# A change to a kernel

A Trainium2 kernel in raw Bass. Each change is traced through the code before it is run; then its result is given, and at the end why.

## The inputs

From the reference program:

~~~python
kernel_name = 'mk_adaln_attn_ffn_d2_seqx_r8_f1a274'
~~~

The reference program's inputs, by name, type and shape:

~~~text
x: float32 [4, 256, 256]
fside_BxSxS_0: float32 [4, 256, 256]
cond_512: float32 [4, 64]
L0_cond_w: float32 [256]
L0_cond_u: float32 [256]
L0_attn_Wq: float32 [256, 256]
L0_attn_Wk: float32 [256, 256]
L0_attn_Wv: float32 [256, 256]
L0_attn_Wo: float32 [256, 256]
L0_cond2_w: float32 [256]
L0_cond2_u: float32 [256]
L0_ffn_w1: float32 [1024, 256]
L0_ffn_g1: float32 [256]
L0_ffn_w2: float32 [1024, 256]
L0_ffn_g2: float32 [256]
L0_ffn_w3: float32 [256, 1024]
L0_ffn_g3: float32 [1024]
L1_cond_w: float32 [256]
L1_cond_u: float32 [256]
L1_attn_in_proj_w: float32 [1344, 256]
L1_attn_conv_w: float32 [768, 4]
L1_attn_conv_b: float32 [768]
L1_attn_dt_bias: float32 [64]
L1_attn_A_log: float32 [64]
L1_attn_D: float32 [64]
L1_attn_norm_w: float32 [512]
L1_attn_out_proj_w: float32 [256, 512]
L1_cond2_w: float32 [256]
L1_cond2_u: float32 [256]
L1_ffn_w_gate: float32 [8, 256]
L1_ffn_w1: float32 [8, 704, 256]
L1_ffn_w2: float32 [8, 256, 704]
L1_ffn_w3: float32 [8, 704, 256]
~~~

## The kernel

This version passes the check below. Parts that the changes do not touch are left out, as marked.

~~~python
import concourse.bass as bass
from concourse import mybir
from contextlib import ExitStack
from math import exp
P = 128
B, T, D = 4, 256, 256
N = B * T
CT = D // P
NT = N // P
HALF = 512
NCH = N // HALF
NH, HD = 16, 16
# ... lines 13 to 22 left out
NE, FF = 8, 704
UNIT = P // 2
NU = 2 * (N * 2 // P + NE // 2)
# ... lines 26 to 42 left out
def build(nc, a, arow, ypair, out):
    F = mybir.dt.float32
    BF = mybir.dt.bfloat16
# ... lines 46 to 50 left out
    with ExitStack() as ctx:
# ... lines 52 to 62 left out
        xT = sb("xT", [P, CT, N])
        A = sb("A", [P, CT, N])
        R = sb("R", [P, 4, NCH, CT * HALF])
# ... lines 66 to 75 left out
        iota = sb("iota", [P, NE])
# ... lines 77 to 90 left out
        wgate = sb("wgate", [P, CT, NE])
# ... lines 92 to 117 left out
        qT, kT = [by_half(13), R[:, 0].rearrange("p c (a n) -> p c a n", a=CT)], by_half(15)
# ... lines 119 to 123 left out
        pt_mid = [R[:, 3, c] for c in range(NCH)]
# ... lines 125 to 149 left out
        sg = R[:, 0:2].rearrange("p m c n -> p (m c n)").rearrange("p (i n) -> p i n", i=NT)
# ... lines 151 to 159 left out
        xw = [w.rearrange("p (c n) -> p c n", c=NC) for w in
              (arena[:, 16 * K + 512:18 * K + 512], R[:, 2].rearrange("p c n -> p (c n)"))]
# ... lines 162 to 180 left out
        xtok = A[:].rearrange("p a n -> p (a n)").rearrange("p (i n) -> p i n", i=NT)
# ... lines 182 to 190 left out
        hb = [R[:, 0].rearrange("p c n -> p (c n)")[:, 768 * i:768 * (i + 1)] for i in range(2)]
        spent_gate = R[:, 1].rearrange("p c n -> p (c n)")
        posoh = spent_gate[:, 0:512].bitcast(BF).rearrange("p (s i n) -> p s i n", s=2, i=NT)
# ... lines 194 to 198 left out
        again = sb("again", [P, 2 * NE])
        iop = sb("iop", [P, UNIT])
# ... lines 201 to 203 left out
        ub = sb("ub", [P, P], BF)
        oneb = sb("oneb", [P, P], BF)
        lg = sb("lg", [P, NT, NE])
        top = dmats[1][:, 512:512 + NT * NE].rearrange("p (i e) -> p i e", i=NT)
        tix = sb("tix", [P, NT, NE], U32)
        tixf = dmats[1][:, 576:576 + NT * NE].rearrange("p (i e) -> p i e", i=NT)
        oh = dmats[1][:, 384:384 + 2 * NT * NE].rearrange("p (s i e) -> p s i e", s=2, i=NT)
        mb = sb("mb", [P, NT, NE], BF)
        pick = dmats[1][:, 640:640 + 2 * NT * NE].rearrange("p (s i e) -> p s i e", s=2, i=NT)
        pick2 = dmats[1][:, 768:768 + 4 * NT * NE].rearrange("p (i l e) -> p i l e", i=2 * NT, l=2)
        rnk = sb("rnk", [P, 2, NT])
        pos = sb("pos", [P, 2, NT])
# ... lines 216 to 221 left out
        nunit = sb("nunit", [P, NE])
        fullodd, cum, etab = (sb(n, [P, 2, NE]) for n in ("fullodd", "cum", "etab"))
        ble = dmats[1][:, 0:FETCHES * 2 * NE].rearrange("p (b l e) -> p b l e", b=FETCHES, l=2)
# ... lines 225 to 231 left out
        PS = ctx.enter_context(nc.psum_tensor("PS", [P, 8, HALF], F))
        PSB = PS[:, :, :].rearrange("p b n -> p (b n)")
        def bank(i, n=HALF):
            return PS[:, i, 0:n]
# ... lines 236 to 243 left out
        NAMES = """dve_self act_self pool_self pe_cond act_cond dve_fmin act_euk dve_fc dve_den act_guess dve_R dve_scan
            act_wabs act_ek pe_wsum dve_winv act_tanh dve_tern act_exw act_atanh dve_ln act_sg dve_A pe_q pe_k pe_v
            act_q dve_k dve_v pe_sc dve_max act_exp pe_pt act_pt pe_z dve_zn pe_wo dve_x pe_at act_atok dve_xq pe_h
            act_sw dve_h act_ss3 pool_z3 dve_scale3 act_y3 dve_hq pe_hqt pe_o act_o pe_ot pe_gate act_gate pe_xbc
            act_cv dve_cv act_xc pe_dt dve_dtx act_sp2 dve_dt pe_tok dve_tok pool_stp pe_seg act_seg pool_m pe_yd
            pe_yo dve_hg act_opw pe_op pe_lg dve_mask pe_rank dve_tab pe_xtok act_xtok pe_xbt act_xbt act_si dve_hb
# ... lines 250 to 252 left out
        S = {n: sem(n) for n in NAMES}
        def chained(eng, own):
            count = {}
            def done(ins, name=own):
                count[name] = count.get(name, 0) + 1
                ins.then_inc(S[name], 1)
                eng.wait_ge(S[name], count[name])
# ... lines 260 to 264 left out
        def _(sp):
# ... lines 266 to 272 left out
            load(xT[:], a["xT"], "x")
            for w, n in enumerate(("w1T", "w2T", "w3T")):
                load(R[:, 1 + w].rearrange("p c n -> p (c n)"), a[n], "ffn")
# ... lines 276 to 281 left out
            for n, m in (("inproj", inproj), ("outproj", outproj), ("convw", convw), ("convb", convb), ("dtb", dtb),
                         ("alog", alog), ("dskip", dskip), ("normw", normw), ("wgate", wgate), ("gtf", gtf), ("lef", lef),
                         ("cmask", cmask)):
                load(m[:], a[n], "ssd")
            for n, m in (("uiota", uiota), ("within_of", within_of), ("again", again), ("iop", iop), ("pcol", pcol),
# ... lines 287 to 298 left out
            for n in range(FETCHES):
# ... lines 300 to 304 left out
                e = sp.value_load(tab[0:1, n:n + 1], min_val=0, max_val=NE - 1)
# ... lines 306 to 317 left out
        def _(pool):
# ... lines 319 to 328 left out
            def roots(c):
                t = slice(4 * c, 4 * c + 4)
                pool.wait_ge(S["dve_msq"], c + 1)
                pool.tensor_tensor(root[:, t], msq[:, t], half[:].broadcast_to([P, 4]), ALU.pow).then_inc(S["pool_root"], 1)
                done(pool.tensor_tensor(rms1[:, t], msq[:, t], mhalf[:].broadcast_to([P, 4]), ALU.pow))
            def out_scales(c):
                t, four = slice(4 * c, 4 * c + 4), [P, 4, 2]
                pool.wait_ge(S["dve_den"], 8 + c + 1)
                done(pool.tensor_tensor(oscale[:, t, :], den[:, t, :], rms1[:, t].unsqueeze(2).broadcast_to(four), ALU.mult))
                pool.tensor_tensor(oscale[:, t, :], oscale[:, t, :], wat[:, 0:2].unsqueeze(1).broadcast_to(four), ALU.mult)\
# ... lines 339 to 344 left out
            def roots3(p):
                t = slice(2 * p, 2 * p + 2)
                pool.wait_ge(S["act_ss3"], 2 * p + 2)
                done(pool.tensor_scalar(msq3[:, t], ss3[:, t], 1.0 / H, 1e-8, ALU.mult, ALU.add))
                pool.tensor_tensor(root3[:, t], msq3[:, t], half[:].broadcast_to([P, 2]), ALU.pow).then_inc(S["pool_root"], 1)
                done(pool.tensor_tensor(rms3[:, t], msq3[:, t], mhalf[:].broadcast_to([P, 2]), ALU.pow))
                done(pool.tensor_scalar(rms3[:, t], rms3[:, t], wat[:, 2:3], None, ALU.mult))
            def out_scales3(p):
                t = slice(2 * p, 2 * p + 2)
# ... lines 354 to 367 left out
            def steps(i):
                if i >= 2:
                    pool.wait_ge(S["pe_seg"], 4 * (i - 1))
                pool.tensor_tensor(stp[i % 2], dA[:, i, :].unsqueeze(2).broadcast_to([P, SH, Q]),
                                   step[:].unsqueeze(1).broadcast_to([P, SH, Q]), ALU.mult).then_inc(S["pool_stp"], 1)
            def masked_decay(i, half):
# ... lines 374 to 376 left out
                pool.tensor_tensor(part, part, gm[i % 2].unsqueeze(1).broadcast_to([P, 32, Q]), ALU.mult).then_inc(S["pool_m"], 1)
# ... lines 378 to 410 left out
        def _(act):
            done = chained(act, "act_self")
            sc = nc.scalar
            LN_EXP = "natural_log_exp_and_others"
            sc.preload_act_table(ACT.Sigmoid)
            act.wait_ge(S["pe_cond"], 1)
            sc.activation(tf[:], bank(7, B), ACT.Sigmoid).then_inc(S["act_cond"], 1)
            sc.preload_act_table_set(LN_EXP)
# ... lines 419 to 451 left out
            def bonus(i):
# ... lines 453 to 455 left out
                for ct in range(CT):
                    cols = slice(ct * HALF, (ct + 1) * HALF)
# ... lines 458 to 469 left out
            for w in range(3):
                done(sc.activation(A[:].rearrange("p a n -> p (a n)"), R[:, 1 + w].rearrange("p c n -> p (c n)"), ACT.Abs,
                                   accum_out=wabs[:, w:w + 1]), "act_wabs")
            def sigmoid_x(m, c):
                act.wait_ge(ld["x"], 16)
                if m:
                    act.wait_ge(S["dve_x"], [0, 4, X_ATT + 4, X_FFN + 4][m] + 4 * c)
                sc.activation(A[:, :, c * HALF:(c + 1) * HALF], xT[:, :, c * HALF:(c + 1) * HALF], ACT.Sigmoid)\
                    .then_inc(S["act_sg"], 1)
            sigmoid_x(0, 0)
            sigmoid_x(0, 1)
            act.wait_ge(S["dve_winv"], 1)
            for w in range(3):
                wv = R[:, 1 + w].rearrange("p c n -> p (c n)")
                sc.activation(wv, wv, ACT.Tanh, scale=winv[:, w:w + 1]).then_inc(S["act_tanh"], 1)
            sc.preload_act_table_set(LN_EXP)
# ... lines 486 to 532 left out
                if u:
                    pt_copy(u - 1)
                if u in (9, 10):
                    queries(1, u - 9, 5)
                if u % 2 and u >= 3:
                    turned_sums(u // 2 - 1)
                for n in PARTS[u]:
                    gate_part(n)
            sc.preload_act_table(ACT.Sigmoid)
            pt_copy(31)
            sigmoid_x(1, 0)
            turned_sums(15)
            sigmoid_x(1, 1)
            sc.preload_act_table(ACT.Silu)
# ... lines 547 to 552 stand in the diff
                    act.wait_ge(S["pe_h"], k + 1)
                    if k >= 2:
                        act.wait_ge(S["dve_h"], k - 1)
                    sc.activation(sw[k % 2], bank(2 * (k % 2)), ACT.Silu, scale=oscale[:, i, 0:1]).then_inc(S["act_sw"], 1)
            def squares(i):
                act.wait_ge(S["dve_h"], 2 * i + 2)
                done(sc.activation(sq3, hh[i % 2], ACT.Square, accum_out=ss3[:, i:i + 1]), "act_ss3")
            def scaled(i):
                act.wait_ge(S["dve_scale3"], i // 2 + 1)
                if i >= 2:
                    act.wait_ge(S["dve_hq"], i - 1)
                sc.activation(y3[i % 2], z3[i % 4], ACT.Identity, scale=iscale3[:, i:i + 1], bias=magic[:])\
                    .then_inc(S["act_y3"], 1)
            def out_rows(i):
# ... lines 567 to 572 left out
            for s in range(NT + 6):
# ... lines 574 to 579 left out
                if s == NT:
                    sc.preload_act_table(ACT.Sigmoid)
                if 0 <= s - 3 < NT:
                    scaled(s - 3)
                if s == 10:
                    sigmoid_x(2, 0)
            sigmoid_x(2, 1)
            act.wait_ge(ld["ssd"], 12 * 16)
            sc.preload_act_table_set(LN_EXP)
# ... lines 589 to 629 left out
            sc.preload_act_table_set(LN_EXP)
# ... lines 631 to 656 left out
            def inverse_root(i):
                act.wait_ge(S["pe_op"], i + 1)
                if i >= 2:
                    act.wait_ge(S["dve_x"], X_FFN + i - 1)
                done(sc.activation(rsb[i % 2], bank(3, P), ACT.Ln, scale=1.0 / DIN, bias=eps5[:]))
                sc.activation(rsb[i % 2], rsb[i % 2], ACT.Exp, scale=-0.5).then_inc(S["act_rs"], 1)
            for q in range(4):
                decays(0, q)
            by_chunk(0)
            for i in range(NT):
                state(i, 1)
                if i + 1 < NT:
                    decays(i + 1, 0)
                    decays(i + 1, 1)
                state(i, 2)
                state(i, 3)
                if i + 1 < NT:
                    decays(i + 1, 2)
                    decays(i + 1, 3)
                if i % 2 == 0:
# ... lines 677 to 688 stand in the diff
            def token_rows(c):
                act.wait_ge(S["pe_at"], c + 5)
                sc.activation(rows[:, 4 * c:4 * c + 4, :], PSB[:, (4 + 2 * c) * HALF:(6 + 2 * c) * HALF].rearrange("p (i n) -> p i n", i=4),
                              ACT.Copy).then_inc(S["act_atok"], 1)
            def token_x(c):
# ... lines 694 to 705 stand in the diff
            sc.activation(tokv[:].rearrange("p s i h v b -> p (s i h) v b")[:, :, 1, :], here[:].rearrange("p i (h b) -> p (i h) b", h=2),
                          ACT.Copy, scale=pcol[:]).then_inc(S["act_xtok"], 1)
            sc.preload_act_table(ACT.Silu)
            def turned_block(b):
                act.wait_ge(S["pe_xbt"], b + 1)
                if b >= 2:
                    act.wait_ge(S["pe_up"], 3 * (b - 1))
                sc.activation(xbT[b % 2].rearrange("p k n -> p (k n)"), bank(6, 256), ACT.Copy).then_inc(S["act_xbt"], 1)
            def silu_block(s):
                kind, u, w = STEPS[s][0], 3 * (s % 2), sl[s % 2]
                if s >= 2:
                    if STEPS[s - 2][0] == "whole":
                        act.wait_ge(S["dve_hb"], s - 1)
                    else:
                        act.wait_ge(S["pe_ht"], TURNED[s - 2])
                m = UNIT if kind == "one" else P
# ... lines 722 to 751 left out
        def _(dve):
# ... lines 753 to 761 left out
            done(v.tensor_tensor(dec[:], ew[:].unsqueeze(3).broadcast_to([P, 4, CT, B]),
                                 hf[:].unsqueeze(1).unsqueeze(1).broadcast_to([P, 4, CT, B]), ALU.mult), "dve_dec")
# ... lines 764 to 772 left out
            def inputs(c):
                bs = slice(c * B // NCH, (c + 1) * B // NCH)
                done(v.tensor_tensor(tiles(fc[:, c, :]), tiles(fT[:, c, :]),
                                     cb[:, bs].unsqueeze(1).unsqueeze(3).broadcast_to([P, CT, B // NCH, T]), ALU.mult))
                dve.wait_ge(S["act_ek"], c + 1)
                done(v.tensor_tensor(ekv[:, c, :], ek[:, c, :], fc[:, c, :], ALU.mult), "dve_fc")
            def gate_step(i, k):
# ... lines 780 to 801 left out
                if k == 6:
                    done(v.scalar_tensor_tensor(R[:, m, c, :], nf, -1.0, df, ALU.mult, ALU.mult), "dve_R")
            def gate(m, c):
                dve.wait_ge(S["act_sg"], 2 * m + c + 1)
                a_ = A[:, :, c * HALF:(c + 1) * HALF]
                done(v.tensor_tensor(a_, a_, R[:, m, c, :].rearrange("p (a n) -> p a n", a=CT), ALU.mult), "dve_A")
# ... lines 808 to 829 left out
            gate(0, 0)
# ... lines 831 to 833 left out
            def ternary(w):
                dve.wait_ge(S["act_tanh"], w + 1)
                done(v.tensor_scalar(wter[:, w, :], R[:, 1 + w].rearrange("p c n -> p (c n)"), MAGIC, MAGIC,
# ... lines 837 to 840 left out
            done(v.tensor_scalar(ub[:], negmask[:], 0.0, None, ALU.is_lt))
            done(v.tensor_copy(oneb[:], ones[:]))
# ... lines 843 to 846 left out
            def add_attention(i):
                dve.wait_ge(S["pe_wo"], i + 1)
                sl = xT[:, :, i * P:(i + 1) * P]
                done(v.tensor_tensor(sl, sl, PS[:, 7, 0:256].rearrange("p (a n) -> p a n", a=CT), ALU.add), "dve_x")
# ... lines 851 to 864 left out
            def gate_part(n):
# ... lines 866 to 868 left out
                if n == 3:
                    gate(0, 1)
# ... lines 871 to 894 left out
            def add_x(psum, mt, ch, name):
                sl = xT[:, mt, ch * HALF:(ch + 1) * HALF]
# ... lines 897 to 902 left out
            gate(1, 0)
            gate(1, 1)
# ... lines 905 to 912 left out
            def denominators(c):
                t = slice(4 * c, 4 * c + 4)
                dve.wait_ge(S["pool_root"], c + 1)
                done(v.scalar_tensor_tensor(den[:, t, :], root[:, t].unsqueeze(2).broadcast_to([P, 4, 2]), 1e-4, peak[:, t, :],
                                            ALU.mult, ALU.max), "dve_den")
                done(v.reciprocal(iden[:, t, :], den[:, t, :]), "dve_iden")
            def quantised(c):
                cols = slice(c * HALF, (c + 1) * HALF)
                dve.wait_ge(S["pe_rows"], c + 1)
                for l in range(2):
                    for ct in range(CT):
                        done(v.scalar_tensor_tensor(yq[l][:, ct, :], A[:, ct, cols], g127[:, ct, l:l + 1],
# ... lines 925 to 936 left out
            def add_tok(i):
                dve.wait_ge(S["pe_ot"], i + 1)
                sl = xT[:, :, i * P:(i + 1) * P]
                done(v.tensor_tensor(sl, sl, PS[:, 7, 0:256].rearrange("p (a n) -> p a n", a=2), ALU.add), "dve_x")
# ... lines 941 to 951 left out
            def scales3(p):
                t = slice(2 * p, 2 * p + 2)
# ... lines 954 to 968 left out
            for s in range(NT + 6):
# ... lines 970 to 981 left out
                if s == 11:
                    gate(2, 0)
            gate(2, 1)
# ... lines 985 to 989 left out
            done(v.tensor_tensor(dt, bank(0).rearrange("p (i h) -> p i h", i=NT),
                                 dtb[:].unsqueeze(1).broadcast_to([P, NT, SH]), ALU.add), "dve_dtx")
            dve.wait_ge(S["act_sp2"], 1)
            done(v.scalar_tensor_tensor(dt, dt, 0.0, ut.rearrange("p (i h) -> p i h", i=NT), ALU.max, ALU.add))
            done(v.tensor_tensor(dA, dt, anegb[:].unsqueeze(1).broadcast_to([P, NT, SH]), ALU.mult), "dve_dt")
# ... lines 995 to 1006 left out
            def per_head(w, m):
                return w.unsqueeze(2).broadcast_to([m, SH, SP_])
# ... lines 1009 to 1026 left out
            def gated(i):
# ... lines 1028 to 1033 left out
                done(v.tensor_tensor(u[:, :, 1:, :], yo[:, :, 1:, :],
                                     es[:, 1:, i, :].rearrange("p c h -> p h c").unsqueeze(3).broadcast_to(later), ALU.mult))
# ... lines 1036 to 1039 left out
                else:
                    full = [P, 16, NC, SP_]
                    done(v.tensor_tensor(vv4, chunked(bank(5)),
                                         est[:, :, i // 2, :].rearrange("p c h -> p h c").unsqueeze(3).broadcast_to(full), ALU.mult))
# ... lines 1044 to 1046 left out
            def add_out(i):
                dve.wait_ge(S["act_rs"], i + 1)
                t2 = t1.rearrange("p (a n) -> p a n", a=CT)
                done(v.tensor_tensor(t2, PS[:, 3, 256:512].rearrange("p (a n) -> p a n", a=CT),
                                     rsb[i % 2].unsqueeze(1).broadcast_to([P, CT, P]), ALU.mult))
                sl = xT[:, :, i * P:(i + 1) * P]
                done(v.tensor_tensor(sl, sl, t2, ALU.add), "dve_x")
            dve.wait_ge(S["act_xc"], 6)
            front(0)
            dve.wait_ge(S["act_gate"], NT)
            for i in range(NT):
                if i:
                    gated(i - 1)
                if i >= 2:
# ... lines 1061 to 1079 stand in the diff
                    done(v.tensor_tensor(oh[:, s, h, :], iota[:].unsqueeze(1).broadcast_to(b48),
# ... lines 1081 to 1103 stand in the diff
                done(v.tensor_scalar(full, full, MAGIC, MAGIC, ALU.add, ALU.subtract))
                done(v.scalar_tensor_tensor(odd, full, -2.0, nunit[:], ALU.mult, ALU.add))
                done(v.tensor_tensor_scan(cum[:].rearrange("p l e -> p (l e)"), again[:], fullodd[:].rearrange("p l e -> p (l e)"), 0.0,
                                          ALU.mult, ALU.add))
                each = [P, FETCHES, NE]
                for l in range(2):
                    done(v.tensor_tensor(ble[:, :, l, :], cum[:, l, :].unsqueeze(1).broadcast_to(each),
                                         within_of[:, l, :].unsqueeze(2).broadcast_to(each), ALU.is_le))
                done(v.tensor_reduce(tabf[:], ble[:].rearrange("p b l e -> p b (l e)"), X, ALU.add))
                done(v.tensor_copy(tabu[:], tabf[:]))
                done(v.tensor_scalar(tab[:], tabu[:], NE - 1, None, ALU.bitwise_and), "dve_tab")
                done(v.scalar_tensor_tensor(etab[:, 0, :], cum[:, 0, :], 2.0, nunit[:], ALU.mult, ALU.subtract))
                done(v.tensor_tensor(etab[:, 1, :], cum[:, 1, :], etab[:, 0, :], ALU.add))
                done(v.scalar_tensor_tensor(etab[:, 1, :], etab[:, 1, :], LASTU + 1.0, odd, ALU.subtract, ALU.mult))
            def tokens_of_blocks():
                each = [P, 2 * NT, NE]
                for l in range(2):
                    done(v.tensor_tensor(pick2[:, :, l, :], oh[:].rearrange("p s i e -> p (s i) e"),
                                         etab[:, l, :].unsqueeze(1).broadcast_to(each), ALU.mult))
                done(v.tensor_reduce(fromtab[:], pick2[:], X, ALU.add))
                q16 = quo[:].rearrange("p s i -> p (s i)")
                done(v.tensor_tensor(unit[:], fromtab[:, :, 0], q16, ALU.add))
                done(v.scalar_tensor_tensor(fromtab[:, :, 1], q16, 0.0, fromtab[:, :, 1], ALU.is_equal, ALU.mult))
                done(v.tensor_tensor(unit[:], unit[:], fromtab[:, :, 1], ALU.subtract))
                each = [P, 2 * NT, NU]
                done(v.tensor_tensor(here[:], uiota[:].unsqueeze(1).broadcast_to(each), unit[:].unsqueeze(2).broadcast_to(each),
                                     ALU.is_equal), "dve_tokv")
                each = [P, 2 * NT, BLK]
                for l in range(2):
                    done(v.tensor_tensor(tokv[:].rearrange("p s i h v b -> p (s i) h v b")[:, :, l, 0, :], here[:, :, BLK * l:BLK * l + BLK],
                                         tcol[:].rearrange("p s i -> p (s i)").unsqueeze(2).broadcast_to(each), ALU.mult), "dve_tokv")
                dve.wait_ge(S["pe_ids"], 1)
                done(v.tensor_copy(spare[:], PS[:, 0, 64 + BLK:64 + 2 * BLK]))
                done(v.scalar_tensor_tensor(idf[:], PS[:, 0, 64:64 + BLK], float(P), spare[:], ALU.mult, ALU.add))
# ... lines 1138 to 1152 stand in the diff
                h = hb[s % 2]
                if kind == "whole":
                    if s >= 2:
                        dve.wait_ge(S["pe_y"], s - 1)
                    dve.wait_ge(S["act_si"], 2 * s + 2)
                    done(v.tensor_tensor(h[:, 512:640], w[:, 512:640], PS[:, u + 1, 256:384], ALU.mult))
                    done(v.tensor_tensor(h[0:64, 640:768], PS[64:128, u + 1, 128:256], w[0:64, 640:768], ALU.mult))
                    dve.wait_ge(S["pe_up"], 3 * s + 3)
                    done(v.tensor_tensor(h[:, 0:512], w[:, 0:512], bank(u + 2), ALU.mult), "dve_hb")
                elif kind == "two":
                    dve.wait_ge(S["act_si"], 2 * s + 2)
                    done(v.tensor_tensor(w[:, 512:640], w[:, 512:640], PS[:, u + 1, 128:256], ALU.mult))
                    done(v.tensor_tensor(w[:, 640:704], w[:, 640:704], PS[:, u + 1, 320:384], ALU.mult))
                    dve.wait_ge(S["pe_up"], 3 * s + 3)
# ... lines 1167 to 1171 left out
            def turned_hidden(s):
# ... lines 1173 to 1179 left out
                else:
                    done(v.tensor_copy(h[:, 0:640].rearrange("p (f n) -> p f n", f=5)[:, :, 0:UNIT],
                                       bank(u, 5 * UNIT).rearrange("p (f n) -> p f n", f=5)))
                    done(v.tensor_copy(h[0:64, 640:640 + UNIT], PS[0:64, u, 5 * UNIT:6 * UNIT]), "dve_ht")
# ... lines 1184 to 1190 left out
            for q in range(4):
# ... lines 1192 to 1195 left out
                two = slice(2 * q, 2 * q + 2)
                done(v.tensor_tensor(xtok[:, two, :], xtok[:, two, :], yw[:, two, :], ALU.add), "dve_out")
        @block.tensor
        def _(pe):
            mm = nc.tensor.matmul
            def acc(dst, pairs, name=None):
                for n, (l, r) in enumerate(pairs):
                    last = mm(dst, l, r, start=(n == 0), stop=(n == len(pairs) - 1))
                if name:
                    last.then_inc(S[name], 1)
                return last
            pe.wait_ge(ld["small"], 64)
            acc(bank(7, B), [(ones[0:64, :], condT[:, :])], "pe_cond")
            pe.wait_ge(S["act_wabs"], 3)
            acc(bank(6, 3), [(ones[:], wabs[:])], "pe_wsum")
            pe.wait_ge(ld["attn"], 48)
            pe.wait_ge(ld["const"], 6 * 16)
            def query_or_key(ch, mt, qk, b):
                acc(bank(b), [(wqkv[:, qk, kt, mt * P:(mt + 1) * P], A[:, kt, ch * HALF:(ch + 1) * HALF]) for kt in range(CT)],
                    "pe_q" if qk == 0 else "pe_k")
            def value(i, dst):
                acc(dst, [(A[:, kt, i * P:(i + 1) * P], wqkv[:, 2, kt, :]) for kt in range(CT)], "pe_v")
            pe.wait_ge(S["dve_A"], 1)
# ... lines 1219 to 1225 left out
            def second_half(u):
                if u == 9:
                    pe.wait_ge(S["dve_A"], 2)
# ... lines 1229 to 1246 left out
            def scores(u):
# ... lines 1248 to 1256 left out
                for j in (0, 2, 1, 3):
                    r = 32 * (2 * (g % 2) + j // 2)
                    mm(PS[:, 2 * (u % 2) + j // 2, (j % 2) * 256:(j % 2) * 256 + n], qT[j % 2][r:r + 32, ch, ct, t:t + P],
                       kT[r:r + 32, ch, ct, (b % 2) * T:(b % 2) * T + n], start=(j % 2 == 0), stop=False)
                for j in range(2):
                    o = PS[:, 2 * (u % 2) + j, :].rearrange("p (e s) -> p e s", e=2)[:, :, tt * P:n]
                    last = mm(o, identb[:], negmask[:].unsqueeze(1).broadcast_to([P, 2, P]), start=False, stop=True)
                last.then_inc(S["pe_sc"], 1)
            def turn(u):
                tt = (u // 4) % 2
                pe.wait_ge(S["act_exp"], 4 * (u + 1))
                if u >= 1:
                    pe.wait_ge(S["act_pt"], u)
                if u == 12:
                    pe.wait_ge(S["dve_k"], 4)
                if u == 20:
                    pe.wait_ge(S["dve_v"], 8)
                for j in range(4):
                    for k in range(tt + 1):
                        c = (j * (tt + 1) + k) * P
                        last = nc.tensor.transpose(PSB[:, 4 * HALF + c:4 * HALF + c + P],
                                                   pr[u % 2][:, j, k * P:(k + 1) * P], ident[:])
                last.then_inc(S["pe_pt"], 1)
            def values(u):
# ... lines 1281 to 1286 left out
                if u % 2 == 0 and p >= 2:
                    pe.wait_ge(S["dve_zn"], p - 1)
                    if p % 2:
                        pe.wait_ge(S["dve_x"], p // 2)
                o = 128 * (u % 2)
                for k in range(tt + 1):
                    for j in range(4):
                        last = mm(PS[32 * j:32 * j + 32, 6 + p % 2, o:o + P], vv[:, 2 * b + k, 4 * g + j, :],
                                  pt(u)[:, (j * (tt + 1) + k) * P:(j * (tt + 1) + k + 1) * P], start=(k == 0), stop=(k == tt))
                last.then_inc(S["pe_z"], 1)
                if u % 2:
                    pe.wait_ge(S["dve_rinv"], p + 1)
                    for h in range(8):
                        j, o = h % 4, 256 + 128 * (h // 4)
                        last = mm(PS[32 * j:32 * j + 32, 6 + p % 2, o:o + P], rinv[:, p % 2, h:h + 1].broadcast_to([P, VW]), ident[:],
                                  start=True, stop=True)
                    last.then_inc(S["pe_r"], 1)
            def project(i):
                pe.wait_ge(S["dve_zn"], 2 * i + 2)
                for mt in range(CT):
                    last = acc(PS[:, 7, mt * P:(mt + 1) * P],
# ... lines 1308 to 1314 left out
            for u in range(34):
                if u + 1 < 32:
                    scores(u + 1)
                if 1 <= u < 33:
                    turn(u - 1)
# ... lines 1320 to 1325 left out
            def turn_in(p):
                pe.wait_ge(S["pool_diag"], 1)
                pe.wait_ge(S["dve_A"], 3 + p // 2)
                if p == 3:
                    pe.wait_ge(S["dve_peak"], 1)
                for i in (2 * p, 2 * p + 1):
                    o = bank(PEAK_BANK[p] + i % 2).rearrange("p (l a n) -> p a l n", l=2, a=CT)
                    for ct in range(CT):
                        last = mm(o[:, ct], A[:, ct, i * P:(i + 1) * P], diagg[:, ct], start=True, stop=True)
                last.then_inc(S["pe_at"], 1)
            def square_sums(c):
                pe.wait_ge(S["act_sq"], c + 1)
                for i in range(4):
                    last = acc(PS[:, 4 + 3 * c, i:i + 1], [(sqf[c][:, ct, i * P:(i + 1) * P], ones[:, 0:1]) for ct in range(CT)])
                last.then_inc(S["pe_ss"], 1)
            def scale_rows(c):
                pe.wait_ge(S["dve_iden"], c + 1)
                pe.wait_ge(S["dve_peak"], c + 2)
                for l in range(2):
                    for i in range(4):
                        last = mm(PS[:, ROWS_BANK[c] + l, i * P:(i + 1) * P],
                                  iden[:, 4 * c + i, l:l + 1].broadcast_to([P, P]), ident[:], start=True, stop=True)
                last.then_inc(S["pe_rows"], 1)
            def hidden(i):
                pe.wait_ge(S["dve_xq"], 2 * (i // 4) + 2)
                for k in (2 * i, 2 * i + 1):
                    if k >= 2:
                        pe.wait_ge(S["dve_h"], k - 1)
                    for l in range(2):
                        last = acc(bank(2 * (k % 2) + l),
# ... lines 1356 to 1366 left out
            def down(i):
# ... lines 1368 to 1370 left out
                acc(bank(4, D), [(hqT[i % 2][:, k, :], wter[:, 2, k * D:(k + 1) * D]) for k in range(HT)],
                    "pe_o")
            def turn_out(i):
                pe.wait_ge(S["act_o"], i + 1)
                if i:
                    pe.wait_ge(S["dve_x"], X_ATT + i)
# ... lines 1377 to 1379 left out
            def steps_in(ch):
                pe.wait_ge(ld["ssd"], 12 * 16)
                pe.wait_ge(S["dve_A"], 5 + ch)
                for i in range(4 * ch, 4 * ch + 4):
                    acc(PS[:, 0, i * SH:(i + 1) * SH], [(A[:, kt, i * P:(i + 1) * P], inproj[:, kt, PROJ - SH:PROJ])
                                                        for kt in range(CT)], "pe_dt")
            def conv_half(n, ch):
                c0 = DIN + XBC_ORDER[n] * P
                acc(bank(XBC_BANK[n] + ch), [(inproj[:, kt, c0:c0 + P], A[:, kt, ch * HALF:(ch + 1) * HALF]) for kt in range(CT)],
# ... lines 1389 to 1411 left out
            pe.wait_ge(S["dve_A"], 6)
# ... lines 1413 to 1416 left out
            def chunk_of(i, c):
                return slice(i * P + c * Q, i * P + (c + 1) * Q)
            def column(l):
                return slice(Q * l, Q * l + Q)
            def decay_sum(n):
# ... lines 1422 to 1424 left out
                if n < NC:
                    m = Q * (n + 1)
                    last = acc(PS[0:m, b, :], [(gtf[0:m, 0:m], dA[0:m].rearrange("p i h -> p (i h)"))])
                else:
                    w, odd = (tri, 0) if n == NC else (lef, 1)
                    k = NT * 16 >> odd
                    for c in range(NC):
                        for l in range(XT):
                            last = acc(PS[column(l), b, c * k:(c + 1) * k],
                                       [(w[:, c * Q:(c + 1) * Q], dA[:, odd::1 + odd, 16 * l:16 * l + 16])])
                last.then_inc(S["pe_w"], 1)
            def gate_in(i):
# ... lines 1437 to 1441 left out
                for c in range(NC):
                    for kt in range(CT):
                        for l in range(XT):
                            last = mm(o[column(l), :, c, :], A[:, kt, chunk_of(i, c)], inproj[:, kt, l * P:(l + 1) * P],
                                      start=(kt == 0), stop=(kt == CT - 1))
# ... lines 1447 to 1460 left out
            def tokens(i):
# ... lines 1462 to 1464 left out
                if i >= 3:
                    pe.wait_ge(S["act_hgt"], i - 2)
                    pe.wait_ge(S["dve_x"], X_FFN + i - 2)
                tok = slice(i * P, (i + 1) * P)
# ... lines 1469 to 1471 left out
                for c in range(NC):
                    last = acc(PS[column(c), 3, P:P + Q], [(xc[:, 4, chunk_of(i, c)], xc[:, 5, chunk_of(i, c)])])
                last.then_inc(S["pe_tok"], 1)
            def segments(i, q):
# ... lines 1476 to 1480 left out
                acc(bank(q % 2), [(ugt[:], stp[i % 2][:, 16 * q:16 * q + 16, :].rearrange("p h t -> p (h t)"))], "pe_seg")
            def state(i, c):
# ... lines 1483 to 1496 left out
                acc(bank(4 + (c - 1) % 2), [(btok[i % 2][0:m, :], xw[i % 2][0:m, c - 1, :])], "pe_s")
            def within(i):
# ... lines 1499 to 1503 left out
                for c in range(NC):
                    for l in range(XT):
                        mm(o[column(l), :, c, :], xc[:, l, chunk_of(i, c)], diag[:, l, :], start=(c == 0), stop=False)
                pe.wait_ge(S["act_xbd"], i + 1)
                pe.wait_ge(S["pool_m"], 2 * i + 2)
                for h in range(16):
                    for l in range(XT):
                        last = mm(PS[column(l), 6, h * Q:(h + 1) * Q], lm[i % 2][:, 16 * l + h, :],
                                  xbd[i % 2][:, 16 * l + h].rearrange("p c q -> p (c q)"), start=False, stop=(h == 15))
                last.then_inc(S["pe_yd"], 1)
            def between(i):
                pe.wait_ge(S["act_s"], SBEF[i] + 3)
                o = bank(7).rearrange("p (h c q) -> p h c q", h=16, c=NC)
                for c in range(1, NC):
                    for l in range(XT):
                        last = acc(o[column(l), :, c, :], [(xc[:, 5, chunk_of(i, c)], sst[:, c - 1, l * P:(l + 1) * P])])
                if i % 2:
                    o = bank(5).rearrange("p (h c q) -> p h c q", h=16, c=NC)
                    for c in range(NC):
                        for l in range(XT):
                            last = acc(o[column(l), :, c, :], [(xc[:, 5, chunk_of(i, c)], sst[:, NC - 1, l * P:(l + 1) * P])])
                last.then_inc(S["pe_yo"], 1)
            def turn(i):
                pe.wait_ge(S["dve_hg"], i + 1)
                pe.wait_ge(S["dve_xw"], min(i + 3, NT))
                for c in range(NC):
                    last = nc.tensor.transpose(PS[:, 2, c * P:(c + 1) * P], hg[i % 2][:, c * P:(c + 1) * P], ident[:])
                last.then_inc(S["pe_t"], 1)
            def output(i):
                pe.wait_ge(S["act_hgt"], i + 1)
                pe.wait_ge(S["dve_tok"], min(i + 3, NT))
                if i >= NT - 2:
                    pe.wait_ge(S["dve_x"], X_FFN + i)
                if i == 0:
                    pe.wait_ge(S["act_opw"], XT)
                acc(PS[:, 3, 0:P], [(ones[:], sqT[i % 2][:, l * P:(l + 1) * P]) for l in range(XT)])
                for mt in range(CT):
                    last = acc(PS[:, 3, 256 + mt * P:256 + (mt + 1) * P],
                               [(outproj[:, l, mt * P:(mt + 1) * P], hgT[i % 2][:, l * P:(l + 1) * P]) for l in range(XT)])
                last.then_inc(S["pe_op"], 1)
# ... lines 1544 to 1547 left out
            for i in range(NT):
                state(i, 1)
                if i + 1 < NT:
                    segments(i + 1, 0)
                    segments(i + 1, 1)
                    tokens(i + 1)
                state(i, 2)
                state(i, 3)
                if i + 1 < NT:
                    segments(i + 1, 2)
                    segments(i + 1, 3)
                if i % 2 == 0:
                    state(i, 4)
                within(i)
                if i:
                    turn(i - 1)
# ... lines 1564 to 1587 stand in the diff
                pe.wait_ge(S["dve_tokv"], 3)
                for n in range(2 * NT):
                    for h in range(2):
                        last = mm(PS[UNIT * h:UNIT * h + UNIT, 0, 64:64 + 2 * BLK], posoh[:, n // NT, n % NT, :],
                                  tokv[:, n // NT, n % NT, h].rearrange("p v b -> p (v b)"), start=(n == 0), stop=(n == 2 * NT - 1))
                last.then_inc(S["pe_ids"], 1)
            def token_x(c):
                for i in range(4):
                    for ct in range(CT):
# ... lines 1597 to 1611 stand in the diff
            token_x(1)
            block_tokens()
            def turn_block(b):
                pe.wait_ge(ld_xin[b % XR], 16 * (b // XR + 1))
                if b:
                    pe.wait_ge(S["act_xbt"], b)
                else:
                    pe.wait_ge(S["act_xtok"], 2)
                for k in range(CT):
                    last = nc.tensor.transpose(PS[:, 6, k * P:(k + 1) * P], xin[:, b % XR, k * P:(k + 1) * P], ident[:])
                last.then_inc(S["pe_xbt"], 1)
            def whole_up(s, part):
                w, u = ring[:, FETCH[s] % RING, :], 3 * (s % 2)
                x = xbT[s % 2]
                for n, t in enumerate(((0, 1, 2, 3), (4, 10, 9), (5, 6, 7, 8))[part]):
                    last = acc(PS[:, u + part, n * P:(n + 1) * P], [(w[:, k * UPW + t * P:k * UPW + (t + 1) * P], x[:, k, :])
                                                                     for k in range(CT)])
                last.then_inc(S["pe_up"], 1)
            def two_up(s, part):
                u, x = 3 * (s % 2), xbT[s % 2]
                for o, c0, n in (((0, 0, 512),), ((0, 512, 128), (128, 1152, 256)), ((0, 640, 512),))[part]:
                    for k in range(CT):
                        for h in range(2):
                            w = ring[:, (FETCH[s] + h) % RING, k * UPW + c0:k * UPW + c0 + n]
                            last = mm(PS[UNIT * h:UNIT * h + UNIT, u + part, o:o + n], x[:, k, UNIT * h:UNIT * h + UNIT], w,
                                      start=(k == 0), stop=(k == CT - 1))
                last.then_inc(S["pe_up"], 1)
            def one_up(s, part):
                u, x = 3 * (s % 2), xbT[s % 2]
                for o, c0, c1, n in (((0, 0, 640, 512),), ((0, 512, 1152, 128), (128, 1280, 1344, 64)))[part]:
                    for k in range(CT):
                        for h in range(2):
                            c = k * UPW + (c0, c1)[h]
                            last = mm(PS[UNIT * h:UNIT * h + UNIT, u + part, o:o + n], x[:, k, 0:UNIT], ring[:, FETCH[s] % RING, c:c + n],
# ... lines 1646 to 1665 left out
            def turn_hidden(s):
                u, w = 3 * (s % 2), sl[s % 2]
                pe.wait_ge(S["dve_hb"], s + 1)
                m = UNIT if STEPS[s][0] == "one" else P
# ... lines 1670 to 1674 left out
            def down_block(s):
# ... lines 1676 to 1688 left out
                if kind == "whole":
                    last = acc(bank(7, D), [(h[:, f * P:(f + 1) * P], down(FETCH[s])[:, f, :]) for f in range(FT)])
                else:
                    for f in range(FT):
                        for l in range(2 if kind == "two" else 1):
                            c = f * P + UNIT * l
                            last = mm(PS[UNIT * l:UNIT * l + UNIT, 7, 0:D], h[:, c:c + UNIT], down(FETCH[s] + l)[:, f, :],
# ... lines 1696 to 1701 left out
                up_block(s, 1)
                if s and STEPS[s - 1][0] != "whole":
                    turn_hidden(s - 1)
                up_block(s, 2)
                if s + 1 < BLK:
                    turn_block(s + 1)
                if s:
                    down_block(s - 1)
            down_block(BLK - 1)
XBC_BANK = (2, 4, 6, 2, 4, 6)
XBC_ORDER = (4, 5, 0, 1, 2, 3)
SBEF = (0, 4, 7, 11, 14, 18, 21, 25)
FRAME = 5
TWICE = (6, 15, 24)
# ... lines 1716 to 1721 stand in the diff
def arrange(x):
    import numpy as np
    f4 = np.float32
    def kt(w):
        return np.ascontiguousarray(w.reshape(-1, P, w.shape[-1]).transpose(1, 0, 2))
    def pv(v):
        return np.ascontiguousarray(v.reshape(-1, P).T)
    def rows(v):
        return np.ascontiguousarray(np.broadcast_to(v, (P,) + v.shape))
    o = {}
    o["xT"] = kt(x["x"].reshape(N, D).T)
    o["fT"] = kt(x["fside_BxSxS_0"].reshape(N, D).T).reshape(P, CT, NCH, HALF).transpose(0, 2, 1, 3).reshape(P, NCH, -1)
    o["condT"] = np.ascontiguousarray(x["cond_512"].T)
    mods = ("L0_cond", "L0_cond2", "L1_cond", "L1_cond2")
    o["wu"] = np.ascontiguousarray(np.stack([np.stack([pv(x[m + "_w"]), pv(x[m + "_u"])], 1) for m in mods], 1))
    o["wqkv"] = np.stack([kt(x["L0_attn_" + n].T) for n in ("Wq", "Wk", "Wv")], 1)
# ... lines 1738 to 1740 left out
    o["w1T"] = kt(x["L0_ffn_w1"].T).reshape(P, -1)
    o["w2T"] = kt(x["L0_ffn_w2"].T).reshape(P, -1)
    o["w3T"] = kt(x["L0_ffn_w3"].T).reshape(P, -1)
# ... lines 1744 to 1746 left out
    o["inproj"] = kt(w.T)
    o["outproj"] = kt(x["L1_attn_out_proj_w"].T)
    o["convw"] = kt(x["L1_attn_conv_w"])
# ... lines 1750 to 1754 left out
    o["wgate"] = kt(x["L1_ffn_w_gate"].T)
    def up(w):
        return w.transpose(0, 2, 1).reshape(NE, CT, P, FF)
    w1, w3 = up(x["L1_ffn_w1"]), up(x["L1_ffn_w3"])
    full = FF // P * P
    both = np.concatenate([w1[..., :full], w3[..., :full], w1[..., full:], w3[..., full:]], 3)
    dn = np.zeros((NE, FT * P, D), f4)
    dn[:, :FF] = x["L1_ffn_w2"].transpose(0, 2, 1)
    o["moe"] = np.concatenate([both.transpose(0, 2, 1, 3).reshape(NE, P, CT * UPW),
                               dn.reshape(NE, FT, P, D).transpose(0, 2, 1, 3).reshape(NE, P, FT * D)], 2)
    o["uiota"] = rows(np.arange(NU).reshape(BLK, 2).T.reshape(-1).astype(f4))
    o["within_of"] = rows(np.array([[u // 2 for u in UNIT_OF],
                                    [LASTU - u if u >= LASTU + 1 - NE else NE for u in UNIT_OF]], dtype=f4))
    o["again"] = rows((np.arange(2 * NE) != NE).astype(f4))
    o["iop"] = rows(np.arange(UNIT, dtype=f4))
# ... lines 1770 to 1785 left out
    o["iota"] = rows(np.arange(NE, dtype=f4))
# ... lines 1787 to 1804 left out
~~~

## The check

Each version is built for the chip and then run in the instruction-level simulator with its race detector on. The run must end, and the outputs must be finite and agree with the reference within bounds. A version can fail by a data race, a semaphore race, a deadlock, NaN or inf, wrong values, a read of memory that it has not written, or a refusal by the build. The simulator fills memory that was never written with NaN and refuses most reads of bytes that still belong to an earlier tile.

## Change 1, to the kernel above

~~~diff
--- before.py
+++ after.py
@@ -547,6 +547,10 @@
             for c in range(2):
                 act.wait_ge(S["dve_A"], 3 + c)
                 sc.activation(sqf[c], A[:, :, c * HALF:(c + 1) * HALF], ACT.Square).then_inc(S["act_sq"], 1)
+            def sigmoid_tiles(g):
+                lo, hi = ROUTE[g]
+                act.wait_ge(S["dve_x"], X_FFN + hi)
+                sc.activation(A[:, :, lo * P:hi * P], xT[:, :, lo * P:hi * P], ACT.Sigmoid).then_inc(S["act_sg"], 1)
             def silu(i):
                 act.wait_ge(S["pool_osc"], i // 4 + 1)
                 for k in (2 * i, 2 * i + 1):
@@ -677,12 +681,15 @@
                     state(i, 4)
                 if i + 1 < NT:
                     by_chunk(i + 1)
+                else:
+                    sigmoid_tiles(1)
+                    sc.preload_act_table_set(LN_EXP)
                 if i:
                     turned(i - 1)
+                    if i == NT - 2:
+                        sigmoid_tiles(0)
+                        sc.preload_act_table_set(LN_EXP)
                     inverse_root(i - 1)
-                if i == NT - 2:
-                    sigmoid_x(3, 0)
-                    sc.preload_act_table_set(LN_EXP)
             turned(NT - 1)
             inverse_root(NT - 1)
             sc.preload_act_table(ACT.Sigmoid)
@@ -694,12 +701,12 @@
                 act.wait_ge(S["pe_xtok"], c + 1)
                 sc.activation(xtok[:, 4 * c:4 * c + 4, :], PSB[:, (4 + 2 * c) * HALF:(6 + 2 * c) * HALF].rearrange("p (i n) -> p i n", i=4),
                               ACT.Copy).then_inc(S["act_xtok"], 1)
+            sigmoid_tiles(2)
             token_rows(0)
-            sigmoid_x(3, 1)
             token_rows(1)
             token_x(0)
             token_x(1)
-            act.wait_ge(S["dve_mask"], 2)
+            act.wait_ge(S["dve_mask"], 3)
             sc.activation(wt[:, 0, :], delta[:], ACT.Sigmoid)
             sc.activation(wt[:, 1, :], delta[:], ACT.Sigmoid, scale=-1.0).then_inc(S["act_xtok"], 1)
             act.wait_ge(S["dve_tokv"], 1)
@@ -1061,19 +1068,26 @@
                     add_out(i - 2)
                 if i + 1 < NT:
                     front(i + 1)
-            gate(3, 0)
+            def gate_tiles(g):
+                lo, hi = ROUTE[g]
+                dve.wait_ge(S["act_sg"], 7 + g)
+                a_ = A[:, :, lo * P:hi * P]
+                r_ = R[:, 3, lo // 4].rearrange("p (a n) -> p a n", a=CT)[:, :, lo % 4 * P:((hi - 1) % 4 + 1) * P]
+                done(v.tensor_tensor(a_, a_, r_, ALU.mult), "dve_A")
+            gate_tiles(0)
+            gate_tiles(1)
             gated(NT - 1)
             add_out(NT - 2)
-            b48 = [P, 4, NE]
-            def top_values(c):
-                h = slice(4 * c, 4 * c + 4)
-                dve.wait_ge(S["pe_lg"], 4 * (c + 1))
-                done(v.tensor_copy(lg[:, h, :], bank(c, 4 * NE).rearrange("p (i e) -> p i e", i=4)))
-                for i in range(4 * c, 4 * c + 4):
+            def top_values(g):
+                lo, hi = ROUTE[g]
+                dve.wait_ge(S["pe_lg"], (6, 2, 8)[g])
+                done(v.tensor_copy(lg[:, lo:hi, :], PS[:, ROUTE_BANK[g], NE * lo:NE * hi].rearrange("p (i e) -> p i e", e=NE)))
+                for i in range(lo, hi):
                     done(v.max(top[:, i, :], lg[:, i, :]))
-            def top_two(c):
-                h = slice(4 * c, 4 * c + 4)
-                for i in range(4 * c, 4 * c + 4):
+            def top_two(g):
+                lo, hi = ROUTE[g]
+                h, b48 = slice(lo, hi), [P, hi - lo, NE]
+                for i in range(lo, hi):
                     done(v.max_index(tix[:, i, :], top[:, i, :], lg[:, i, :]))
                 done(v.tensor_copy(tixf[:, h, 0:2], tix[:, h, 0:2]))
                 for s in range(2):
@@ -1081,23 +1095,27 @@
                                          tixf[:, h, s:s + 1].broadcast_to(b48), ALU.is_equal))
                 done(v.tensor_tensor(delta[:, h], top[:, h, 0], top[:, h, 1], ALU.subtract))
                 done(v.tensor_tensor(mb[:, h, :], oh[:, 0, h, :], oh[:, 1, h, :], ALU.add), "dve_mask")
-            def places(c):
-                h = slice(4 * c, 4 * c + 4)
+            def places(g):
+                lo, hi = ROUTE[g]
+                h = slice(lo, hi)
                 dve.wait_ge(ld["route"], 7 * 16)
-                dve.wait_ge(S["pe_rank"], 2 * c + 1)
+                dve.wait_ge(S["pe_rank"], (1, 2, 4)[g])
                 for s in range(2):
-                    done(v.tensor_tensor(pick[:, s, h, :], bank(c, 4 * NE).rearrange("p (i e) -> p i e", i=4), oh[:, s, h, :], ALU.mult))
+                    done(v.tensor_tensor(pick[:, s, h, :], PS[:, ROUTE_BANK[g], NE * lo:NE * hi].rearrange("p (i e) -> p i e", e=NE), oh[:, s, h, :],
+                                         ALU.mult))
                 done(v.tensor_reduce(rnk[:, :, h], pick[:, :, h, :], X, ALU.add))
                 done(v.tensor_scalar(quo[:, :, h], rnk[:, :, h], 1.0 / UNIT, -31.5 / UNIT, ALU.mult, ALU.add))
                 done(v.tensor_scalar(quo[:, :, h], quo[:, :, h], MAGIC, MAGIC, ALU.add, ALU.subtract))
                 done(v.scalar_tensor_tensor(pos[:, :, h], quo[:, :, h], -float(UNIT), rnk[:, :, h], ALU.mult, ALU.add))
-                four = [P, 4, UNIT]
+            def place_rows(g):
+                lo, hi = ROUTE[g]
+                h, some = slice(lo, hi), [P, hi - lo, UNIT]
                 for s in range(2):
-                    done(v.tensor_tensor(posoh[:, s, h, :], iop[:].unsqueeze(1).broadcast_to(four),
-                                         pos[:, s, h].unsqueeze(2).broadcast_to(four), ALU.is_equal))
+                    done(v.tensor_tensor(posoh[:, s, h, :], iop[:].unsqueeze(1).broadcast_to(some),
+                                         pos[:, s, h].unsqueeze(2).broadcast_to(some), ALU.is_equal))
             def blocks():
                 full, odd = fullodd[:, 0, :], fullodd[:, 1, :]
-                dve.wait_ge(S["pe_rank"], 2)
+                dve.wait_ge(S["pe_rank"], 3)
                 done(v.tensor_scalar(nunit[:], bank(2, NE), 1.0 / UNIT, 31.5 / UNIT, ALU.mult, ALU.add))
                 done(v.tensor_scalar(full, bank(2, NE), 1.0 / P, -0.5 / P, ALU.mult, ALU.add))
                 done(v.tensor_scalar(nunit[:], nunit[:], MAGIC, MAGIC, ALU.add, ALU.subtract))
@@ -1138,15 +1156,21 @@
                 done(v.scalar_tensor_tensor(spare[:], idf[:], 0.0, padrow[:], ALU.is_equal, ALU.mult))
                 done(v.scalar_tensor_tensor(oid[:], idf[:], float(OUT), spare[:], ALU.add, ALU.add))
                 done(v.tensor_scalar(gid[:], oid[:], N - 1, None, ALU.bitwise_and), "dve_gid")
+            top_values(1)
+            top_two(1)
             top_values(0)
             top_two(0)
             add_out(NT - 1)
-            gate(3, 1)
-            top_values(1)
-            top_two(1)
             places(0)
+            gate_tiles(2)
+            place_rows(0)
+            places(1)
+            top_values(2)
+            top_two(2)
+            place_rows(1)
             blocks()
-            places(1)
+            places(2)
+            place_rows(2)
             tokens_of_blocks()
             def hidden_block(s):
                 kind, u, w = STEPS[s][0], 3 * (s % 2), sl[s % 2]
@@ -1564,24 +1588,23 @@
                 between(i)
                 if i:
                     output(i - 1)
-            def logits(c):
-                pe.wait_ge(S["dve_A"], 7 + c)
-                for i in range(4 * c, 4 * c + 4):
-                    acc(PS[:, c, (i % 4) * NE:(i % 4 + 1) * NE], [(A[:, kt, i * P:(i + 1) * P], wgate[:, kt, :]) for kt in range(CT)], "pe_lg")
+            def logits(g):
+                pe.wait_ge(S["dve_A"], 7 + g)
+                for i in range(*ROUTE[g]):
+                    acc(PS[:, ROUTE_BANK[g], i * NE:(i + 1) * NE], [(A[:, kt, i * P:(i + 1) * P], wgate[:, kt, :]) for kt in range(CT)], "pe_lg")
             def token_rows(c):
                 for i in range(4):
                     for ct in range(CT):
                         n = (4 + 2 * c) * HALF + i * D + ct * P
                         last = nc.tensor.transpose(PSB[:, n:n + P], A[:, ct, (4 * c + i) * P:(4 * c + i + 1) * P], ident[:])
                 last.then_inc(S["pe_at"], 1)
-            def ranks(c):
-                pe.wait_ge(S["dve_mask"], c + 1)
-                if c:
+            def ranks(g):
+                pe.wait_ge(S["dve_mask"], (2, 2, 3)[g])
+                if g == 2:
                     acc(bank(2, NE), [(oneb[:], mb[:, k, :]) for k in range(NT)], "pe_rank")
-                o = bank(c, 4 * NE).rearrange("p (i e) -> p i e", i=4)
-                for i in range(4):
-                    for k in range(4 * c + i + 1):
-                        last = mm(o[:, i, :], ub[:] if k == 4 * c + i else oneb[:], mb[:, k, :], start=(k == 0), stop=(k == 4 * c + i))
+                for i in range(*ROUTE[g]):
+                    for k in range(i + 1):
+                        last = mm(PS[:, ROUTE_BANK[g], i * NE:(i + 1) * NE], ub[:] if k == i else oneb[:], mb[:, k, :], start=(k == 0), stop=(k == i))
                 last.then_inc(S["pe_rank"], 1)
             def block_tokens():
                 pe.wait_ge(S["act_xtok"], 4)
@@ -1597,15 +1620,16 @@
                         n = (4 + 2 * c) * HALF + i * D + ct * P
                         last = nc.tensor.transpose(PSB[:, n:n + P], xT[:, ct, (4 * c + i) * P:(4 * c + i + 1) * P], ident[:])
                 last.then_inc(S["pe_xtok"], 1)
+            logits(1)
+            turn(NT - 1)
             logits(0)
-            turn(NT - 1)
+            output(NT - 1)
             token_rows(0)
-            output(NT - 1)
             ranks(0)
-            logits(1)
-            pe.wait_ge(S["dve_x"], X_SSD)
+            ranks(1)
+            logits(2)
             token_rows(1)
-            ranks(1)
+            ranks(2)
             pe.wait_ge(S["act_atok"], 1)
             token_x(0)
             pe.wait_ge(S["act_atok"], 2)
@@ -1716,6 +1740,8 @@
 PARTS = [range(u + sum(k < u for k in TWICE), u + 1 + sum(k <= u for k in TWICE)) for u in range(32)]
 PEAK_BANK = (0, 2, 5, 0)
 ROWS_BANK = (2, 5)
+ROUTE = ((0, 4), (4, 6), (6, 8))
+ROUTE_BANK = (0, 1, 3)
 X_ATT = NT
 X_FFN = X_ATT + NT
 X_SSD = X_FFN + NT
~~~

### Trace

1. Hunks in order.
 - ACT: new `sigmoid_tiles(g)` over `ROUTE` = (0,4),(4,6),(6,8). Touches `A`, `xT`, `dve_x`, `act_sg`.
 - ACT SSD loop: `sigmoid_tiles(1)` at i=7 before `turned(6)`; `sigmoid_tiles(0)` at i=6 between `turned(5)` and `inverse_root(5)`.
 - ACT tail: `sigmoid_tiles(2)` before `token_rows(0)`; the `dve_mask` wait goes from 2 to 3.
 - DVE: `gate_tiles`; `top_values`, `top_two`, `places` by group; `place_rows` split off; waits on `pe_lg` (6,2,8) and `pe_rank` (1,2,4); `blocks` waits for 3. PSUM banks 0, 1, 3.
 - DVE tail: new call order.
 - PE: `logits` and `ranks` by group, new call order; the `dve_x` >= X_SSD wait is removed.
 - Constants `ROUTE` and `ROUTE_BANK` = (0,1,3).

2. `act_sg` and `dve_A` counts. Three pairs of `sigmoid_x` (m = 0, 1, 2) give `act_sg` 6. ACT then issues tiles(0) at i=6 (7), tiles(1) at i=7 (8) and tiles(2) after the loop (9). `gate_tiles(g)` waits 7+g in the order 0, 1, 2. `dve_A` stands at 6 after `gate(2, 1)`, and `logits(g)` waits 7+g. All counts agree.

3. Does each sigmoid read finished xT columns? `add_out(k)` brings `dve_x` to X_FFN+k+1. tiles(0) waits X_FFN+4, tiles 0..3; tiles(1) waits X_FFN+6, tiles 4, 5; tiles(2) waits X_FFN+8. The column ranges 0:512, 512:768 and 768:1024 match.

4. The gate operand. g=0: `R[:, 3, 0]`, columns 0 to (3%4+1)*128 = 512. g=1: `R[:, 3, 1]`, 0 to (5%4+1)*128 = 256. g=2: 256 to 512. Shapes are [P,2,512], [P,2,256] and [P,2,256], equal to the A slices. `R[:, 3, 1]` is now read before `gated(7)`. Its writer is `gate_step` at k == 6, run by `gate_part` on DVE in the attention part: `PARTS` counts 32+3 = 35 = 7 frames of `FRAME` 5, with one more frame seemingly run ahead of `gate(0, 0)`. The call lines are left out, but the earlier read is still in the same late phase.

5. Does ACT block on something that needs ACT? At i=6, tiles(0) needs `add_out(3)`, run by DVE at i=5, which needs `act_rs` 4 from ACT at i=4. At i=7, tiles(1) needs `add_out(5)`, run by DVE at i=7 after `gated(6)`. It needs `act_rs` 6, from `inverse_root(5)` at ACT i=6, which needs `pe_op` 6 from `output(5)`, which needs `act_hgt` 6 from `turned(5)`, issued before tiles(0). `output(5)` also needs `dve_tok` 8, from the DVE front for tile 7 at i=6. No cycle.

6. PE and DVE at the loop end. PE i=7: `turn(6)` needs `dve_hg` 7, given by `gated(6)`; `output(6)` needs `act_hgt` 7 from `turned(6)`, after tiles(1), and X_FFN+6. Then `logits(1)` needs `dve_A` 8. DVE after its loop runs gate 0 and gate 1, which need only `act_sg` 7 and 8. Then `gated(7)` lets `turn(7)` go; `add_out(6)` needs `act_rs` 7, from `output(6)`. `output(7)` waits X_FFN+7, which is `add_out(6)`. DVE next does top_values(1) (`pe_lg` 2), top_values(0) (`pe_lg` 6, issued before `output(7)`), and `add_out(7)` on `act_rs` 8. Closed.

7. The remaining tail. PE: `token_rows(0)`, `ranks(0)` and `ranks(1)` on `dve_mask` 2, then `logits(2)` on `dve_A` 9. DVE: `places(0)` on `pe_rank` 1, then `gate_tiles(2)` on `act_sg` 9. ACT gives that once `add_out(7)` is done, and before its wait for `pe_at` 5. `places(1)` has `pe_rank` 2 ahead of `logits(2)`. `top_values(2)` needs `pe_lg` 2+4+2 = 8. Mask 3 opens `ranks(2)`: the count matmul raises `pe_rank` to 3, the last rank matmul to 4. `blocks` waits 3 and `places(2)` waits 4. No cycle and no early release; each counter has one incrementing engine.

8. Mask order. top_two(1) gives 1 and top_two(0) gives 2, so at 2 `mb[:, 0:6]` is written. `ranks(0)` reads k up to 3, `ranks(1)` up to 5. `ranks(2)` reads all eight at 3. ACT reads the whole of `delta` at 3, and each delta slice precedes its mask increment.

9. PSUM banks 0 and 1. Their earlier contents are segments, read by ACT. `within(7)` waits `pool_m` 16, past the decays of tile 7. logits(1) writes bank 1 columns 32:48; DVE reads them after `pe_lg` 2 while PE writes bank 0, a different bank. logits(0) fills bank 0 columns 0:32, read once all four tiles are in. `ranks(0)` and `ranks(1)` overwrite only after mask 2, past both reads. PE's next bank 0 write, in `block_tokens`, waits `dve_tokv` 3, after all `places`.

10. Bank 3 is the new choice. Could `logits(2)` collide with `inverse_root(7)` on ACT or `add_out(7)` on DVE, or destroy output sums? `output(7)` precedes it on PE. `add_out(7)` follows `act_rs` 8 and has completed (`done`) before `gate_tiles(2)` raises `dve_A` to 9. So both readers are past. The Trainium skill's PSUM page warns that a start matmul clears bits across the bank and quadrants; no other group is open there, and each 8-column group closes before the next. `ranks(2)` writes banks 2 and 3 after mask 3, past the lg copy. `blocks` reads bank 2 while PE works on bank 3.

11. Bank 2 counts: `turned(7)` reads bank 2 before `output(7)` can start, and mask 3 is later. `token_rows(0)` writes banks 4, 5; `gated(7)` reads bank 5, and `turn(7)` waited `dve_hg` 8 earlier on PE.

12. The removed X_SSD wait protected xT in `token_x` and tile 7. `logits(2)` waits `dve_A` 9, raised after `add_out(7)`; it precedes `token_rows(1)` and both `token_x`. Covered.

13. Overwriting A. tiles(1) now writes A columns 512:768 at i=7. Printed readers are `gate_in`, `conv_half` and `steps_in`; DVE waited `act_gate` NT and `act_xc` 6 before its SSD loop, and X_FFN+6 follows. `xtok` overlays A but is written after `pe_xtok`, behind `token_rows(1)` on PE. Other overlays on A would be in lines left out; none is printed.

14. Indexing. `PS[:, ROUTE_BANK[g], NE*lo:NE*hi]` with `e=NE` matches absolute columns i*NE in `logits` and `ranks`. `b48` and `some` have hi-lo tiles. All posoh slices are written before `tokens_of_blocks` raises `dve_tokv`. The scratch views of `dmats[1]` (0:368, 384:512, 512:576, 576:640, 640:768, 768:1024) are disjoint, and their first use still follows `gated(7)`.

15. ACT tables: each mid-loop sigmoid is followed by `preload_act_table_set(LN_EXP)` before `inverse_root`; tiles(2) follows a Sigmoid preload.

16. Forecast. No fault was found. The riskiest access is `logits(2)` into bank 3 beside the last output tile, closed by `pe.wait_ge(S["dve_A"], 7 + g)` with g=2. What remains is unseen aliasing of A's upper columns and unseen waiters on the renumbered counters. A pass is expected.

Verdict before the run: it passes the check (chance of passing: 87 in 100).

### Result

The version passed the check. It also gave the right result on a Trainium2 chip.

## Why change 1 passed

A near version failed with a data race:

~~~text
PsumBankConflict: PSUM bank conflict (core 0): DVE READ(PS) and the earlier PE WRITE(PS) both use PSUM bank 0, partitions 0-31, and nothing orders them: the earlier instruction is PE instruction #2450 and engine DVE is only synchronized with PE instructions through #2438.
Prior Instruction I-6766 :  PE Matmult out=[dt.float32@PS_set+24:[[4096, 128], [1, 8]]] in=[dt.float32@wgate_set+8:[[16, 128], [1, 8]], dt.float32@A_set+1408:[[2048, 128], [1, 128]]] start_tensor_calc=False stop_tensor_calc=True tile_size=(128, 128) tile_position=(0, 0)  update:S[pe_lg]++1
[cut]
~~~

From that version to this one:

~~~diff
--- before.py
+++ after.py
@@ -1082,5 +1082,5 @@
                 lo, hi = ROUTE[g]
                 dve.wait_ge(S["pe_lg"], (6, 2, 8)[g])
-                done(v.tensor_copy(lg[:, lo:hi, :], PS[:, 0, NE * lo:NE * hi].rearrange("p (i e) -> p i e", e=NE)))
+                done(v.tensor_copy(lg[:, lo:hi, :], PS[:, ROUTE_BANK[g], NE * lo:NE * hi].rearrange("p (i e) -> p i e", e=NE)))
                 for i in range(lo, hi):
                     done(v.max(top[:, i, :], lg[:, i, :]))
@@ -1102,5 +1102,5 @@
                 dve.wait_ge(S["pe_rank"], (1, 2, 4)[g])
                 for s in range(2):
-                    done(v.tensor_tensor(pick[:, s, h, :], PS[:, 0, NE * lo:NE * hi].rearrange("p (i e) -> p i e", e=NE), oh[:, s, h, :],
+                    done(v.tensor_tensor(pick[:, s, h, :], PS[:, ROUTE_BANK[g], NE * lo:NE * hi].rearrange("p (i e) -> p i e", e=NE), oh[:, s, h, :],
                                          ALU.mult))
                 done(v.tensor_reduce(rnk[:, :, h], pick[:, :, h, :], X, ALU.add))
@@ -1592,5 +1592,5 @@
                 pe.wait_ge(S["dve_A"], 7 + g)
                 for i in range(*ROUTE[g]):
-                    acc(PS[:, 0, i * NE:(i + 1) * NE], [(A[:, kt, i * P:(i + 1) * P], wgate[:, kt, :]) for kt in range(CT)], "pe_lg")
+                    acc(PS[:, ROUTE_BANK[g], i * NE:(i + 1) * NE], [(A[:, kt, i * P:(i + 1) * P], wgate[:, kt, :]) for kt in range(CT)], "pe_lg")
             def token_rows(c):
                 for i in range(4):
@@ -1605,5 +1605,5 @@
                 for i in range(*ROUTE[g]):
                     for k in range(i + 1):
-                        last = mm(PS[:, 0, i * NE:(i + 1) * NE], ub[:] if k == i else oneb[:], mb[:, k, :], start=(k == 0), stop=(k == i))
+                        last = mm(PS[:, ROUTE_BANK[g], i * NE:(i + 1) * NE], ub[:] if k == i else oneb[:], mb[:, k, :], start=(k == 0), stop=(k == i))
                 last.then_inc(S["pe_rank"], 1)
             def block_tokens():
@@ -1742,4 +1742,5 @@
 ROWS_BANK = (2, 5)
 ROUTE = ((0, 4), (4, 6), (6, 8))
+ROUTE_BANK = (0, 1, 3)
 X_ATT = NT
 X_FFN = X_ATT + NT
~~~

The easiest place to break is the first routing read. PE issues `logits(1)`, `turn(NT - 1)`, `logits(0)` with no wait on DVE's copy. DVE's `top_values(1)` waits only for `pe_lg` 2, so it can read tiles 4 and 5 while PE writes tiles 0 to 3. `ROUTE_BANK = (0, 1, 3)` keeps the read in bank 1 and the writes in bank 0.

The near version put every group in bank 0. Its named write, `PS_set+24` from `A_set+1408`, is tile 3, kt 1 (1024 + 384), the last matmul of `logits(0)`. DVE was synchronized only through #2438. The 12 instructions up to #2450 fit the eight matmuls of `logits(0)` and four transposes of `turn(NT - 1)`. The read is therefore likely `top_values(1)`, since the message does not name it.

The Trainium skill's PSUM page gives the deciding rule: two engines on one bank and quadrant collide even at disjoint columns. The message applies the same bank rule.

The same split covers `places(0)`, released at `pe_rank` 1 while `ranks(1)` may write bank 1, and `places(1)`, released at 2 while `logits(2)` may write bank 3. Whether those pairs alone would be reported is not run.

The trace in hindsight. Step 9 decided it: "DVE reads them after `pe_lg` 2 while PE writes bank 0, a different bank". Step 9 did not work through `places(0)` beside `ranks(1)`, nor step 7 `places(1)` beside `logits(2)`; the bank split covers both. Step 4's frame "seemingly run ahead" was a guess, and step 9's segments "read by ACT" and step 13's absence of other overlays rested on left-out lines. The simulator pass settles the doubts about unseen waiters and aliasing for that check; the separate chip run gave the right result.

To carry over. When a change lets one engine read a finished group's PSUM results while TensorE goes on to the next group without a wait, check that the two groups lie in different banks, not merely in different columns.
